# A change to a kernel

A Trainium2 kernel in raw Bass. Each change is traced through the code before it is run; then its result is given, and at the end why.

## The inputs

From the reference program:

~~~python
kernel_name = 'mk_prb_d1_jaxref_r2_1632b0'
~~~

The reference program's inputs, by name, type and shape:

~~~text
L0_attn_x: float32 [8, 1024, 512]
L0_attn_wq: float32 [512, 16, 32]
L0_attn_wk: float32 [512, 16, 32]
L0_attn_wv: float32 [512, 16, 32]
L0_attn_wo: float32 [512, 512]
L0_attn_omega: float32 [128, 32]
L0_attn_ln1_g: float32 [512]
L0_attn_ln1_b: float32 [512]
L0_attn_w1: float32 [512, 2048]
L0_attn_b1: float32 [2048]
L0_attn_w2: float32 [2048, 512]
L0_attn_b2: float32 [512]
L0_attn_ln2_g: float32 [512]
L0_attn_ln2_b: float32 [512]
L0_ffn_W_r: float32 [512, 512]
L0_ffn_W_k: float32 [512, 512]
L0_ffn_W_v: float32 [512, 512]
L0_ffn_mu_r: float32 [512]
L0_ffn_mu_k: float32 [512]
~~~

## The kernel

This version passes the check below. Parts that the changes do not touch are left out, as marked.

~~~python
import concourse.bass as bass
from concourse import mybir
from collections import namedtuple
from contextlib import ExitStack, nullcontext
FP32 = mybir.dt.float32
FP32R = mybir.dt.float32r
ALU = mybir.AluOpType
ACT = mybir.ActivationFunctionType
AX = mybir.AxisListType
P = 128
D = 512
H = 16
KD = D // H
M = 128
FF = 2048
NC = D // P
HC = P // KD
FC = FF // P
KW = KD + 2
TG = 2
GT = TG * P
W = D
KB = 1024
# ... lines 24 to 31 stand in the diff
          ("omegaT_lo", 512), ("ident", 512), ("mu", 32))
ATTEND_LATE = (("sq", 128), ("top", 128), ("below", 128), ("den", 128), ("rden", 128), ("mask", 32), ("n1_stats", 64),
# ... lines 34 to 57 left out
KEYS_OVER = (("wk_hi", "wk_hi", 0), ("wk_lo", "wk_lo", 0), ("wq_hi", "wr_hi", 0), ("wq_lo", "wr_lo", 0),
             ("wv_hi", "wv_hi", 0), ("wv_lo", "wv_lo", 0), ("xT0_hi", "wo_hi", 0), ("xT0_lo", "wo_hi", 4096),
# ... lines 60 to 65 stand in the diff
             ("ident", "ident", 0))
SHARED = (("wk_hi", (P, NC, D), FP32R), ("wk_lo", (P, NC, D), FP32R), ("wr_hi", (P, NC, D), FP32R),
          ("wr_lo", (P, NC, D), FP32R), ("wv_hi", (P, NC, D), FP32R), ("wv_lo", (P, NC, D), FP32R),
# ... lines 69 to 75 stand in the diff
             ("sq", 128), ("top", 128), ("below", 128), ("n0_stats", 64), ("n0_mv", 32), ("n0_base", 32),
             ("n0_negmean", 32), ("n0_power", 32), ("n0_rstd", 32), ("n0_shift", 32))
USCALE = float(KD) ** -0.25
# ... lines 79 to 81 left out
class Scope:
    def __init__(self, nc, name, places=None, shared=()):
        self.nc, self.name, self.places, self.shared, self.sems = nc, name, places, shared, []
    def sbuf_tensor(self, name, shape, dt):
        if name in self.shared:
            return nullcontext(self.shared[name])
        if self.places is None:
            return self.nc.sbuf_tensor(self.name + name, shape, dt)
        return nullcontext(self.nc.alloc_sbuf_tensor_at(self.name + name, shape, dt, offset=self.places[name]))
    def psum_tensor(self, name, shape, dt):
        return self.nc.psum_tensor(self.name + name, shape, dt)
    def sem(self, name):
        self.sems.append(self.nc.alloc_semaphore(self.name + name))
        return self.sems[-1]
def end_of(nc, *scopes):
# ... lines 97 to 103 stand in the diff
    for name, size in tensors:
        places[name] = at
# ... lines 106 to 111 stand in the diff
        self.full = mem.sem(name + "_full")
        self.free = mem.sem(name + "_free")
# ... lines 114 to 116 left out
        self.hi = ctx.enter_context(mem.sbuf_tensor(name + "_hi", shape, FP32R))
# ... lines 118 to 122 left out
def wait(eng, sem, value):
    if isinstance(value, int) and value <= 0:
        return
    eng.wait_ge(sem, value)
def wait_alone(eng, sem, value, passed):
    wait(eng, sem, value)
    eng.sem_inc(passed, 1)
def product(pe, out, stationary, moving, start, stop):
    for n, (a, b) in enumerate(TERMS):
        last = pe.matmul(out, stationary[a], moving[b], start=start and n == 0,
                         stop=stop and n == len(TERMS) - 1)
    return last
# ... lines 135 to 140 left out
def by_group(dram):
    return dram.rearrange("(g t p) d -> g p t d", t=TG, p=P)
# ... lines 143 to 149 left out
def split_weights(mem, ctx, name, weights, stages, banks=(), ident=None):
    loaded = [mem.sem(f"{name}_loaded{s}") for s in range(len(stages))]
# ... lines 152 to 156 left out
    for n, (_, dst, turned) in enumerate(weights):
# ... lines 158 to 167 left out
    def load(sp, part=every):
# ... lines 169 to 173 left out
    def turn(pe, part=every):
# ... lines 175 to 184 left out
    def hi(act, part=every):
        for n, src, dst, fill, _ in steps:
# ... lines 187 to 193 left out
    def lo(dve, part=every):
        for k, (n, src, dst, _, _) in enumerate(steps):
# ... lines 196 to 200 left out
class Norm:
    def __init__(self, mem, ctx, name, eps):
        def sb(n, shape):
            return ctx.enter_context(mem.sbuf_tensor(f"{name}_{n}", shape, FP32))
# ... lines 205 to 234 left out
PE_KEYS_END = (("keys", "kv", 0, -3), ("keys", "turn_x", 1, -1), ("keys", "proj", 0, -2), ("keys", "k", 0, -1), ("keys", "kv", 1, -3),
               ("keys", "k", 1, -1), ("keys", "q", 0, -1), ("keys", "proj", 1, -2), ("keys", "turn_k", 0, -1),
               ("keys", "kv", 2, -3), ("keys", "kv", 3, -3), ("keys", "turn_k", 1, -1), ("keys", "q", 1, -1),
               ("keys", "v", 0, -1), ("keys", "proj", 0, -1), ("keys", "v", 1, -1), ("keys", "kv", 0, -2),
               ("keys", "fold", 0, -3), ("keys", "kv", 1, -2), ("keys", "kv", 2, -2), ("keys", "proj", 1, -1),
# ... lines 240 to 250 stand in the diff
                ("keys", "pk", 1, -1), ("keys", "pk", 2, -1), ("next", "lo", 1, 0), ("keys", "pk", 3, -1),
# ... lines 252 to 256 left out
ACT_KEYS_END = (("keys", "k", 0, -1), ("keys", "exp", 0, -2), ("keys", "exp", 1, -2), ("keys", "exp", 2, -2),
                ("keys", "exp", 3, -2), ("keys", "k", 1, -1), ("keys", "q", 0, -1), ("keys", "exp", 4, -2),
                ("keys", "exp", 5, -2), ("keys", "exp", 6, -2), ("keys", "exp", 7, -2), ("keys", "q", 1, -1), ("keys", "v_out", 0, -1), ("keys", "exp", 0, -1),
# ... lines 260 to 281 stand in the diff
            return ctx.enter_context(mem.sbuf_tensor(name, shape, dt))
        def sem(name):
            return mem.sem(name)
        w = {n: Pair(mem, ctx, "w" + n, [P, NC, D]) for n in "qkv"}
        omT = sb("omegaT", [P, M])
        ident = sb("ident", [P, P])
        om4 = sb("om4", [P, HC * KD])
        xin = sb("xin", [P, TG, D])
        xn = sb("xn", [P, TG, D])
# ... lines 291 to 296 stand in the diff
        v = [sb(f"v_parts{n}", [P, TG, D]) for n in range(2)]
        sq = sb("sq", [P, TG, H])
        top = sb("top", [P, TG, NC, HC])
        below = sb("below", [P, TG, H])
        e = [sb(f"e{t}", [P, NC, HC * M]) for t in range(TG)]
        pk = [sb(f"pk{t}", [P, NC, HC * M]) for t in range(TG)]
# ... lines 303 to 307 left out
        norm = Norm(mem, ctx, "n0", EPS0)
# ... lines 309 to 315 stand in the diff
        feat = [Bank(mem, ctx, f"feat{j}") for j in range(HC)]
        k_bank, q_bank, v_bank = (ring[1], ring[0]), (ring[2], ring[1]), (ring[2], ring[1])
        sp_passed, pool_passed = sem("sp_passed"), sem("pool_passed")
# ... lines 319 to 321 left out
        x_loaded, xn_ready, xn_stored = sem("x_loaded"), sem("xn_ready"), sem("xn_stored")
        x_turned, x_split = sem("x_turned"), sem("x_split")
        k_turned, k_split = sem("k_turned"), sem("k_split")
        kv_full, kv_added = sem("kv_full"), sem("kv_added")
        k_full, k_free = [sem(f"k_full{t}") for t in range(TG)], [sem(f"k_free{t}") for t in range(TG)]
# ... lines 327 to 333 stand in the diff
        e_ready = [sem(f"e_ready{t}") for t in range(TG)]
# ... lines 335 to 341 left out
        for n, src in (("k", wk), ("q", wq), ("v", wv)):
# ... lines 343 to 350 left out
        for n, src in (("k", w_k), ("r", w_r), ("v", w_v), ("o", wo)):
# ... lines 352 to 357 left out
        load_next, turn_next, hi_next, lo_next, next_split, next_through = split_weights(
            mem, ctx, "w2", next_halves, [stage[:, :, :] for stage in next_stages], next_banks, ident)
# ... lines 360 to 371 left out
        def rows(j):
            return slice(j * KD, (j + 1) * KD)
        PE_BODY = [("kv", 0, -1), ("turn_x", 1, 1), ("kv", 1, -1), ("proj", 0, 0), ("k", 0, 1), ("k", 1, 1),
                   ("kv", 2, -1), ("q", 0, 1), ("proj", 1, 0), ("turn_k", 0, 1), ("kv", 3, -1), ("q", 1, 1),
# ... lines 376 to 382 stand in the diff
                    ("v_out", 0, 1), ("fold", 0, -1), ("exp", 6, 0), ("turn_x", 0, 2), ("exp", 7, 0), ("v_out", 1, 1), ("turn_x", 1, 2), ]
        POOL_BODY = [("whole", 0, 1), ("stats", 0, 2), ("z", 0, 0), ("z", 1, 0), ("z", 2, 0), ("z", 3, 0),
                     ("z", 4, 0), ("z", 5, 0), ("z", 6, 0), ("z", 7, 0)]
        SP_BODY = [("x", 0, 2), ("whole", 0, 1), ("sums", 0, -1), ("norm", 0, 2), ("q", 1, 1)]
# ... lines 387 to 393 stand in the diff
                for job, n, lead in order:
# ... lines 395 to 414 left out
        def _(sp):
            for j in range(HC):
                sp.dma_start(om4[:, j * KD:(j + 1) * KD], omega).then_inc(omega_loaded, 16)
            def do(job, n, g, b, i):
# ... lines 419 to 423 left out
                if job == "norm":
                    sp.wait_ge(xn_ready, TG * g + TG)
                    sp.dma_start(xn_g[g], xn[:, :, :]).then_inc(xn_stored, 16)
                if job == "whole":
# ... lines 428 to 436 stand in the diff
                    sp.dma_start(kv_d[b], kv_out[:, :, :].rearrange("p h k -> p (h k)")).then_inc(sums_stored, 16)
            def do_next(job, n):
# ... lines 439 to 450 left out
                    load_next(sp, (n,))
# ... lines 452 to 460 stand in the diff
            sp.wait_ge(xT_stored, 16 * G)
            sp.wait_ge(u_stored, 16 * G)
            sp.wait_ge(sums_stored, 16 * n_batches)
        @block.gpsimd
        def _(pool):
# ... lines 466 to 471 left out
            def do(job, n, g, b, i):
# ... lines 473 to 480 left out
                if job == "z":
# ... lines 482 to 486 left out
                    else:
# ... lines 488 to 492 left out
                        pool.tensor_tensor((z_all if last_of_batch else z_sum)[:, c, :], z_sum[:, c, :], e[t][:, c, :],
                                           ALU.add).then_inc(z_added[t], 1)
            def do_next(job, n):
# ... lines 496 to 502 stand in the diff
                    pool.wait_ge(early.mix_hi, 1)
                    pool.tensor_tensor(mix_next[1][:, :, :], mixed_next[:, :, :], f32(mix_next[0][:, :, :]), ALU.subtract)\
                        .then_inc(early.mix_ready, 1)
# ... lines 506 to 508 left out
        def _(act):
            act.wait_ge(omega_turned, 1)
            act.activation(omT[:, :], turn[:, 0:M], ACT.Copy).then_inc(omega_ready, 1)
            def do(job, n, g, b, i):
# ... lines 513 to 521 left out
                if job == "turn_x":
# ... lines 523 to 526 left out
# ... lines 527 to 534 stand in the diff
                    wait(act, sq_ready[n], g)
                    act.activation(uk[:, n, :], k_bank[n][:, :], ACT.Copy, scale=USCALE)
                    act.activation(squares[n][:, :], k_bank[n][:, :], ACT.Square, scale=USCALE).then_inc(k_free[n], 1)
# ... lines 538 to 562 left out
            def do_next(job, n):
# ... lines 564 to 569 left out
# ... lines 570 to 580 stand in the diff
        def _(dve):
            def do(job, n, g, b, i):
# ... lines 583 to 592 left out
                if job == "turn_k":
# ... lines 594 to 596 left out
                    dve.tensor_copy(kT[:, 2 * n:2 * n + 2, :], turn_halves).then_inc(k_split, 1)
                if job == "sq":
                    dve.wait_ge(k_free[n], g + 1)
# ... lines 600 to 605 stand in the diff
                        dve.wait_ge(feat[j].full, t + 1)
                        dve.tensor_reduce(top[:, n, :, j:j + 1], feat[j].t[:, :].rearrange("p (c m) -> p c m", c=NC),
                                          AX.X, ALU.max).then_inc(top_ready, 1)
# ... lines 609 to 647 left out
        def _(pe):
# ... lines 649 to 652 left out
            def do(job, n, g, b, i):
# ... lines 654 to 674 left out
                if job in ("q", "k", "v"):
# ... lines 676 to 692 left out
                    if job == "v":
# ... lines 694 to 701 stand in the diff
# ... lines 702 to 754 left out
            def do_next(job, n):
                if job == "turn":
                    if n == 0:
                        pe.wait_ge(k_split, 2 * G)
# ... lines 759 to 787 stand in the diff
        def sb(name, shape, dt=FP32):
            return ctx.enter_context(mem.sbuf_tensor(name, shape, dt))
        def sem(name):
            return mem.sem(name)
        w = {n: Pair(mem, ctx, "w" + n, [P, NC, D]) for n in ("k", "r", "v", "o")}
        omT = sb("omegaT", [P, M])
        ident = sb("ident", [P, P])
        mask = sb("mask", [P, NC])
# ... lines 796 to 806 stand in the diff
        mix = [Pair(mem, ctx, f"mix{n}", [P, NC, GT]) for n in range(2)]
# ... lines 808 to 814 stand in the diff
# ... lines 815 to 818 left out
        raw = sb("raw", [P, NC, 2 * GT])
# ... lines 820 to 822 left out
        oT = Pair(mem, ctx, "oT", [P, NC, GT])
        norm = Norm(mem, ctx, "n1", EPS1)
# ... lines 825 to 831 stand in the diff
        sp_passed = sem("sp_passed")
        mask_made, pick_ready = sem("mask_made"), sem("pick_ready")
# ... lines 834 to 842 stand in the diff
# ... lines 843 to 848 left out
        below_turned, belowT_ready = sem("below_turned"), sem("belowT_ready")
        e_ready = [sem(f"e_ready{j}") for j in range(HC)]
        den_stored, den_loaded, rden_ready = sem("den_stored"), sem("den_loaded"), sem("rden_ready")
        rden_stored, rep_loaded, o_ready = sem("rden_stored"), sem("rep_loaded"), sem("o_ready")
        oT_hi, oT_ready = sem("oT_hi"), sem("oT_ready")
        part_loaded, part_made, part_hi = sem("part_loaded"), sem("part_made"), sem("part_hi")
# ... lines 855 to 879 stand in the diff
# ... lines 880 to 891 left out
        def sync(sp):
            load_kv(sp, 0)
            for dst, src in ((gain[:, :], row_on_all(ln1_g, D)), (offset[:, :], row_on_all(ln1_b, D))):
# ... lines 895 to 905 stand in the diff
                if job == "kv":
                    wait_alone(sp, kvz_ready, 2 * b + 2, sp_passed)
# ... lines 908 to 995 left out
        def scalar(act):
            def exps(cc, j, g):
# ... lines 998 to 1012 stand in the diff
                        wait(act, feat[j].full, 4 * g)
                    act.activation(belowT[:, :], turn[:, 0:GT], ACT.Copy).then_inc(belowT_ready, 1)
# ... lines 1015 to 1064 left out
            act.activation(pick[:, :, :], mask[:, :].unsqueeze(2).broadcast_to([P, NC, M]), ACT.Copy).then_inc(pick_ready, 1)
            run(act, do, ACT_BODY)
# ... lines 1067 to 1076 stand in the diff
                    for c in range(NC):
# ... lines 1078 to 1087 left out
                if job == "top":
                    for j in range(HC):
                        dve.wait_ge(feat[j].full, 4 * g + n + 1)
# ... lines 1091 to 1100 stand in the diff
                    wait(dve, below_turned, g)
# ... lines 1102 to 1141 left out
        def tensor(pe):
# ... lines 1143 to 1173 stand in the diff
                if job == "feat":
                    for c in range(2):
                        cols = slice(c * GT, (c + 1) * GT)
# ... lines 1177 to 1183 stand in the diff
                                pe.wait_ge(pick_ready, 1)
# ... lines 1185 to 1231 left out
                    last.then_inc(out_full[n], 1)
# ... lines 1233 to 1239 stand in the diff
    G = n_groups
    x_g, y_g, r_g, out_g = by_group(x), by_group(y_d), by_group(r_d), by_group(out)
    NH = FC // 2
    HB = 4
    NQ = 3
    Q = D // 2
    mem = Scope(nc, "ffn_", places)
    ctx = ExitStack()
    with ctx:
        def sb(name, shape, dt=FP32):
            return ctx.enter_context(mem.sbuf_tensor(name, shape, dt))
        def sem(name):
            return mem.sem(name)
# ... lines 1253 to 1272 left out
        turn = [Bank(mem, ctx, f"turn{n}") for n in range(2)]
        sums = [result[0].t, hidden[2].t, hidden[3].t, result[1].t]
        sp_passed = sem("sp_passed")
# ... lines 1276 to 1297 left out
        loaded = [sem(f"w3_loaded{n}") for n in range(len(stages))]
# ... lines 1299 to 1306 left out
        DVE_BODY = [("w1", 1, 0), ("hs", 1, 0), ("stats", 0, -1), ("w1", 2, 0), ("hs", 2, 0), ("w1", 3, 0), ("hs", 3, 0),
                    ("final", 0, -1), ("yb", 0, 0), ("w1", 4, 0), ("hs", 4, 0), ("w1", 5, 0), ("hs", 5, 0), ("base", 0, 0),
                    ("w1", 6, 0), ("hs", 6, 0),
                    ("turn", 0, 1), ("w1", 7, 0), ("hs", 7, 0), ("w1", 0, 1), ("hs", 0, 1), ("end", 0, 0)]
        POOL_BODY = [("end", 0, 0)]
        SP_BODY = [("t", 2, 0), ("t", 3, 0), ("t", 4, 0), ("end", 0, -1), ("base", 0, 0), ("t", 5, 0), ("t", 6, 0),
                   ("t", 7, 0), ("t", 0, 1), ("t", 1, 1)]
# ... lines 1314 to 1324 left out
        def room(n):
            return ((left.k_full, G), (left.r_full, G), (left.r_full, G), (left.out_full, G), (left.num_full, NC * G),
                    (left.num_full, NC * G), (left.wo_full, G), (left.wo_full, G))[n]
# ... lines 1328 to 1335 stand in the diff
                    if n == 0:
                        sp.wait_ge(left.mix_full, 2 * G)
# ... lines 1338 to 1388 left out
        def gpsimd(pool):
            norm.init(pool)
# ... lines 1391 to 1397 stand in the diff
                                       ALU.add).then_inc(yb_ready, 1)
# ... lines 1399 to 1592 left out
        def tensor(pe):
            def do(job, n, g):
# ... lines 1595 to 1621 left out
                if job == "w2" and g == 0:
                    pe.wait_ge(h_ready[n % HB], n // HB + 1)
                    pe.wait_ge(w_split, 2 * n + 2)
# ... lines 1625 to 1631 stand in the diff
# ... lines 1632 to 1708 left out
def performer_and_gated_block(nc, x, wq, wk, wv, wo, omega, ln1_g, ln1_b, w1, b1, w2, b2, ln2_g, ln2_b,
                              w_r, w_k, w_v, mu_r, mu_k, out):
    B, S, _ = x.shape
    n_groups = B * S // GT
    rows = [B * S, D]
    x_rows = x.rearrange("b s d -> (b s) d")
# ... lines 1715 to 1721 stand in the diff
    places, alone = lay_out(SBUF_START, *ATTEND)
# ... lines 1723 to 1729 left out
    scope = Scope(nc, "early_")
    early = Early(scope, *[scope.sem(name) for name in Early._fields[1:]])
    shared = {name: nc.alloc_sbuf_tensor_at("shared_" + name, list(shape), dt, offset=places[name])
              for name, shape, dt in SHARED}
    keys_pass(nc, keys_places, shared, early, wo, w_r, w_k, w_v, mu_r, mu_k, x_rows, wq, wk, wv, omega, xn_d, xT_d, u_d, kv_d,
              B, S // GT)
    den_d = nc.dram_tensor("den_d", [n_groups, HC, NC, GT], FP32, kind="Internal").ap()
    rden_d = nc.dram_tensor("rden_d", [n_groups, HC, NC, GT], FP32, kind="Internal").ap()
    part_d = nc.dram_tensor("part_d", [FC // 2, P, 4, 2, D // 2], FP32, kind="Internal").ap()
    attend, left, ident = attend_pass(nc, places, shared, early, ln1_g, ln1_b, w2, xn_d, xT_d, u_d, kv_d, y_d, r_d, den_d,
                                      rden_d, part_d, B, S // GT)
# ... lines 1741 to 1745 left out
        for where, job, n, g in order:
# ... lines 1747 to 1801 left out
~~~

## The check

Each version is built for the chip and then run in the instruction-level simulator with its race detector on. The run must end, and the outputs must be finite and agree with the reference within bounds. A version can fail by a data race, a semaphore race, a deadlock, NaN or inf, wrong values, a read of memory that it has not written, or a refusal by the build. The simulator fills memory that was never written with NaN and refuses most reads of bytes that still belong to an earlier tile. The race detector takes semaphore waits and drains, with what follows from them, as order. Queue order serves between TensorE's matmuls and transposes, except in the row-tile case below; on another engine it does not order a compute instruction's write after an earlier compute instruction's read, whatever the distance. It also counts as data races, when nothing orders them, two engines on one PSUM bank and 32-partition quadrant, reads included; two matmuls from different row tiles of one tiling mode into one bank and quadrant; and two Pool instructions in which different Q7 cores both read or both write the same 16 partitions, the cores being counted from each operand's start partition. A wait on an engine's compute instruction covers its earlier compute instructions. Most reads of SBUF or PSUM bytes last written under another tensor's name are refused, padding included.

## Change 1, to the kernel above

~~~diff
--- before.py
+++ after.py
@@ -24,8 +24,8 @@
 SBUF_START, SBUF_END = 16512, 229344
 ATTEND = (("wk_hi", 8192), ("wk_lo", 8192), ("wr_hi", 8192), ("wr_lo", 8192), ("mix0_hi", 4096), ("mix0_lo", 4096),
           ("mix1_hi", 4096), ("mix1_lo", 4096), ("wv_hi", 8192), ("wv_lo", 8192), ("kvz_hi", 8192), ("kvz_lo", 8192),
-          ("pT0_hi", 2048), ("pT0_lo", 2048), ("pT1_hi", 2048), ("pT1_lo", 2048), ("pT2_hi", 2048), ("pT2_lo", 2048),
-          ("pT3_hi", 2048), ("pT3_lo", 2048), ("wo_hi", 8192), ("wo_lo", 8192), ("raw", 8192), ("oT_hi", 4096),
+          ("pT0_hi", 2048), ("pT0_lo", 2048), ("pT1_hi", 2048), ("pT1_lo", 2048), ("pT2_hi", 2048), ("pT3_hi", 2048),
+          ("sq_all", 4096), ("wo_hi", 8192), ("wo_lo", 8192), ("raw", 8192), ("oT_hi", 4096),
           ("oT_lo", 4096), ("diff", 4096), ("mixed", 4096), ("xTf", 4128), ("uq", 4096), ("act_k20", 2048),
           ("act_k21", 2048), ("qT", 4096), ("qT_lo", 4096), ("ka_hi", 4096), ("ka_lo", 4096), ("gate", 4096),
           ("squares", 2048), ("pick", 2048), ("o", 4096), ("xb", 4096), ("y", 4096), ("omegaT", 512),
@@ -60,6 +60,7 @@
              ("xT1_hi", "wo_lo", 0), ("xT1_lo", "wo_lo", 4096), ("xin", "gate", 0), ("xn", "xb", 0),
              ("xT_whole", "y", 0), ("uq", "diff", 0), ("uk", "mixed", 0), ("squares0", "xTf", 0),
              ("squares1", "xTf", 2048), ("v_parts0", "uq", 0), ("v_parts1", "ka_hi", 0), ("kT", "qT", 0),
+             ("uq_turned", "o", 0), ("q_squares0", "act_k20", 0), ("q_squares1", "act_k21", 0),
              ("e0", "kvz_hi", 0), ("e1", "kvz_lo", 0), ("pk0", "pT0_hi", 0),
              ("pk1", "raw", 0), ("kv_sum0", "mix1_hi", 0),
              ("kv_sum1", "squares", 0), ("omegaT", "omegaT", 0),
@@ -69,7 +70,7 @@
           ("wo_hi", (P, NC, D), FP32R), ("wo_lo", (P, NC, D), FP32R), ("mix0_hi", (P, NC, GT), FP32R),
           ("mix0_lo", (P, NC, GT), FP32R), ("qT", (P, NC, GT), FP32),
           ("xTf", (P, NC, 1 + GT), FP32), ("mu", (P, 2, NC), FP32), ("diff", (P, NC, GT), FP32),
-          ("mixed", (P, NC, GT), FP32), ("uq", (P, TG, D), FP32), ("gate", (P, TG, D), FP32),
+          ("mixed", (P, NC, GT), FP32), ("sq_all", (P, 32, TG, H), FP32), ("gate", (P, TG, D), FP32),
           ("xb", (P, TG, D), FP32), ("y", (P, TG, D), FP32), ("omegaT", (P, M), FP32),
           ("ident", (P, P), FP32))
 KEYS_LATE = (("z_sum", 8192), ("z_all", 8192), ("kv_out", 2176), ("fold_z", 512), ("om4", 512),
@@ -97,7 +98,7 @@
     nc.all_engine_barrier()
     nc.clear_and_free_semaphores([s for scope in scopes for s in scope.sems])
     nc.all_engine_barrier()
-Early = namedtuple("Early", "scope q_loaded x_loaded mu_loaded carried diff_ready mix_full mix_hi mix_ready q_turned q_split")
+Early = namedtuple("Early", "scope q_loaded x_loaded mu_loaded carried diff_ready mix_full mix_hi mix_ready")
 Programs = namedtuple("Programs", "sync gpsimd scalar vector tensor scope")
 def lay_out(at, *tensors):
     places = {}
@@ -106,6 +107,12 @@
         at += size
     assert at <= SBUF_END
     return places, at
+def tile_of(cols, t):
+    return cols.rearrange("p (n t) -> p t n", t=TG)[:, t]
+def load_turned(sp, dst, src, loaded):
+    for b in range(HC):
+        sp.dma_start(dst[b * KD:(b + 1) * KD, :, :].rearrange("p c (a n) -> p c a n", a=HC),
+                     src.rearrange("(a i) (c b) n -> b i c a n", a=HC, b=HC)[b]).then_inc(loaded, 16)
 class Bank:
     def __init__(self, mem, ctx, name):
         self.t = ctx.enter_context(mem.psum_tensor(name, [P, W], FP32))
@@ -240,11 +247,12 @@
                ("keys", "kv", 3, -2), ("keys", "fold", 0, -2), ("next", "turn", 0, 0), ("next", "turn", 1, 0),
                ("next", "turn", 2, 0), ("next", "turn", 3, 0), ("keys", "kv", 0, -1), ("next", "turn", 4, 0),
                ("keys", "kv", 1, -1), ("next", "turn", 5, 0), ("keys", "kv", 2, -1), ("keys", "kv", 3, -1),
-               ("next", "turn_q", 0, 0), ("keys", "fold", 0, -1), ("next", "turn_q", 1, 0))
+               ("keys", "fold", 0, -1))
 DVE_KEYS_END = (("keys", "top", 0, -2), ("keys", "kv", 0, -3), ("keys", "sq", 0, -1), ("keys", "kv", 1, -3),
                 ("keys", "top", 1, -2), ("keys", "turn_k", 0, -1), ("keys", "kv", 2, -3), ("keys", "sq", 1, -1),
                 ("keys", "pk", 0, -2), ("keys", "pk", 1, -2), ("keys", "pk", 2, -2), ("next", "first", 0, 0),
-                ("keys", "kv", 3, -3), ("keys", "turn_k", 1, -1), ("keys", "pk", 3, -2), ("keys", "pk", 4, -2),
+                ("keys", "kv", 3, -3), ("keys", "turn_k", 1, -1), ("keys", "turn_q", 0, -1), ("keys", "turn_q", 1, -1),
+                ("keys", "sq_q", 0, -1), ("keys", "sq_q", 1, -1), ("keys", "pk", 3, -2), ("keys", "pk", 4, -2),
                 ("keys", "top", 0, -1), ("keys", "kv", 0, -2), ("keys", "pk", 5, -2),
                 ("keys", "pk", 6, -2), ("keys", "pk", 7, -2), ("keys", "kv", 1, -2), ("keys", "kv", 2, -2),
                 ("keys", "top", 1, -1), ("keys", "pk", 0, -1), ("next", "lo", 0, 0),
@@ -260,22 +268,22 @@
                 ("keys", "exp", 1, -1), ("keys", "exp", 2, -1), ("keys", "exp", 3, -1), ("keys", "v_out", 1, -1), ("keys", "fold", 0, -3), ("keys", "fold", 0, -2), ("next", "hi", 0, 0), ("keys", "exp", 4, -1),
                 ("keys", "exp", 5, -1), ("next", "hi", 1, 0), ("keys", "exp", 6, -1), ("next", "hi", 2, 0), ("keys", "exp", 7, -1),
                 ("next", "hi", 3, 0), ("next", "hi", 4, 0), ("next", "hi", 5, 0),
-                ("next", "hi", 6, 0), ("next", "mix", 0, 0), ("next", "turn_q", 0, 0), ("keys", "fold", 0, -1),
-                ("next", "hi", 7, 0), ("next", "turn_q", 1, 0))
+                ("next", "hi", 6, 0), ("next", "mix", 0, 0), ("keys", "fold", 0, -1),
+                ("next", "hi", 7, 0))
 POOL_KEYS_END = (("keys", "z", 0, -2), ("keys", "z", 1, -2), ("keys", "z", 2, -2), ("keys", "z", 3, -2),
                  ("keys", "z", 4, -2), ("keys", "z", 5, -2), ("keys", "z", 6, -2), ("keys", "z", 7, -2),
                  ("keys", "whole", 0, -1), ("keys", "z", 0, -1), ("keys", "z", 1, -1), ("keys", "z", 2, -1),
                  ("keys", "z", 3, -1), ("keys", "z", 4, -1), ("keys", "z", 5, -1), ("keys", "z", 6, -1),
                  ("keys", "z", 7, -1), ("next", "diff", 0, 0), ("next", "mix", 0, 0))
 SP_KEYS_END = (("next", "w", 0, 0), ("keys", "q", 1, -1), ("next", "x", 0, 0), ("next", "mu", 0, 0),
-               ("next", "w", 1, 0), ("keys", "whole", 0, -1), ("next", "uq", 0, 0), ("next", "w", 2, 0),
-               ("next", "w", 3, 0), ("keys", "sums", 0, -3), ("keys", "sums", 0, -2), ("next", "w", 4, 0),
+               ("next", "w", 1, 0), ("keys", "whole", 0, -1), ("next", "w", 2, 0),
+               ("next", "w", 3, 0), ("next", "q", 0, 0), ("keys", "sums", 0, -3), ("keys", "sums", 0, -2), ("next", "w", 4, 0),
                ("next", "w", 5, 0), ("next", "w", 6, 0), ("next", "w", 7, 0), ("keys", "sums", 0, -1))
 def keys_pass(nc, places, shared, early, wo, w_r, w_k, w_v, mu_r, mu_k, x, wq, wk, wv, omega, xn_d, xT_d, u_d, kv_d, n_batches, groups_per_batch):
     G = n_batches * groups_per_batch
     GB = groups_per_batch
-    x_g, xn_g, u_g = by_group(x), by_group(xn_d), by_group(u_d)
-    mem = Scope(nc, "keys_", places, {name: shared[name] for name in ("omegaT", "ident")})
+    x_g, xn_g = by_group(x), by_group(xn_d)
+    mem = Scope(nc, "keys_", places, {name: shared[name] for name in ("omegaT", "ident", "sq_all")})
     ctx = ExitStack()
     with ctx:
         def sb(name, shape, dt=FP32):
@@ -291,6 +299,9 @@
         xT = [Pair(mem, ctx, f"xT{n}", [P, NC, GT]) for n in range(2)]
         xT_whole = sb("xT_whole", [P, NC, GT])
         uq = sb("uq", [P, TG, D])
+        uq_turned = sb("uq_turned", [P, H, KD, TG])
+        q_squares = [sb(f"q_squares{t}", [P, D]) for t in range(TG)]
+        sq_all = sb("sq_all", [P, 32, TG, H])
         uk = sb("uk", [P, TG, D])
         squares = [sb(f"squares{t}", [P, D]) for t in range(TG)]
         kT = sb("kT", [P, NC, GT])
@@ -309,7 +320,7 @@
         w_next = {n: (shared[f"w{n}_hi"], shared[f"w{n}_lo"]) for n in ("k", "r", "v", "o")}
         qT_next, mix_next = shared["qT"], (shared["mix0_hi"], shared["mix0_lo"])
         xT_next, mu_next = shared["xTf"], shared["mu"]
-        diff_next, mixed_next, uq_next = shared["diff"], shared["mixed"], shared["uq"]
+        diff_next, mixed_next = shared["diff"], shared["mixed"]
         ring = [ctx.enter_context(mem.psum_tensor(f"ring{n}", [P, W], FP32)) for n in range(3)]
         turn = ctx.enter_context(mem.psum_tensor("turn", [P, W], FP32))
         turn_halves = turn[:, :].rearrange("p (a n) -> p a n", a=2)
@@ -327,7 +338,7 @@
         q_full, q_free = [sem(f"q_full{t}") for t in range(TG)], [sem(f"q_free{t}") for t in range(TG)]
         v_full, v_free = [sem(f"v_full{t}") for t in range(TG)], [sem(f"v_free{t}") for t in range(TG)]
         fold_made, folded, fold_out = sem("fold_made"), sem("folded"), sem("fold_out")
-        xT_hi, u_stored = sem("xT_hi"), sem("u_stored")
+        xT_hi, u_turned, u_stored, q_sq_ready = sem("xT_hi"), sem("u_turned"), sem("u_stored"), sem("q_sq_ready")
         xT_whole_ready, xT_stored = sem("xT_whole_ready"), sem("xT_stored")
         sq_ready = [sem(f"sq_ready{t}") for t in range(TG)]
         top_ready, below_ready = sem("top_ready"), sem("below_ready")
@@ -376,7 +387,7 @@
                    ("turn_k", 1, 1), ("v", 0, 1), ("fold", 0, -1), ("turn_x", 0, 2), ("v", 1, 1)]
         DVE_BODY = [("kv", 0, -1), ("top", 0, 0), ("stats", 0, 2), ("kv", 1, -1), ("kv", 2, -1), ("top", 1, 0),
                     ("turn_k", 0, 1), ("pk", 0, 0), ("pk", 1, 0), ("kv", 3, -1), ("turn_k", 1, 1), ("pk", 2, 0),
-                    ("pk", 3, 0), ("pk", 4, 0), ("sq", 0, 1), ("sq", 1, 1), ("pk", 5, 0),
+                    ("pk", 3, 0), ("pk", 4, 0), ("sq", 0, 1), ("sq", 1, 1), ("turn_q", 0, 1), ("turn_q", 1, 1), ("sq_q", 0, 1), ("sq_q", 1, 1), ("pk", 5, 0),
                     ("turn_x", 0, 2), ("pk", 6, 0), ("turn_x", 1, 2), ("pk", 7, 0)]
         ACT_BODY = [("k", 0, 1), ("exp", 0, 0), ("exp", 1, 0), ("exp", 2, 0), ("exp", 3, 0), ("k", 1, 1),
                     ("norm", 0, 2), ("q", 0, 1), ("exp", 4, 0), ("q", 1, 1), ("exp", 5, 0),
@@ -387,7 +398,7 @@
         HEAD = [("x", 0, 0), ("stats", 0, 0), ("weights", 0, 0), ("norm", 0, 0), ("turn_x", 0, 0), ("turn_x", 1, 0),
                 ("x", 0, 1), ("whole", 0, 0), ("weights", 1, 0), ("k", 0, 0), ("weights", 2, 0), ("k", 1, 0),
                 ("stats", 0, 1), ("sq", 0, 0), ("q", 0, 0), ("norm", 0, 1), ("sq", 1, 0), ("q", 1, 0),
-                ("turn_k", 0, 0), ("turn_k", 1, 0), ("v", 0, 0), ("v_out", 0, 0), ("v", 1, 0), ("v_out", 1, 0),
+                ("turn_k", 0, 0), ("turn_k", 1, 0), ("turn_q", 0, 0), ("turn_q", 1, 0), ("sq_q", 0, 0), ("sq_q", 1, 0), ("v", 0, 0), ("v_out", 0, 0), ("v", 1, 0), ("v_out", 1, 0),
                 ("turn_x", 0, 1), ("turn_x", 1, 1)]
         def run(eng, do, order, head=HEAD):
             def body(g, b, i):
@@ -428,9 +439,8 @@
                     wait_alone(sp, xT_whole_ready, g + 1, sp_passed)
                     sp.dma_start(xT_d[g], xT_whole[:, :, :]).then_inc(xT_stored, 16)
                 if job == "q" and n == 1:
-                    for t in range(TG):
-                        sp.wait_ge(q_free[t], g + 1)
-                    sp.dma_start(u_g[g], uq[:, :, :]).then_inc(u_stored, 16)
+                    wait_alone(sp, u_turned, TG * g + TG, sp_passed)
+                    sp.dma_start(u_d[g], uq_turned[:, :, :, :].rearrange("p b j t -> p b (j t)")).then_inc(u_stored, 16)
                 if job == "sums":
                     b = (g + 1) // GB - 1
                     wait_alone(sp, fold_out, NC * b + NC, sp_passed)
@@ -452,9 +462,11 @@
                 if job == "x":
                     sp.wait_ge(early.carried, 1)
                     sp.dma_start(xT_next[:, :, 1:1 + GT], xT_d[0]).then_inc(early.x_loaded, 16)
-                if job == "uq":
-                    sp.wait_ge(kv_full, NC * (G - 1))
-                    sp.dma_start(uq_next[:, :, :], u_g[0]).then_inc(early.q_loaded, 16)
+                if job == "q":
+                    for j in range(HC):
+                        sp.wait_ge(feat[j].full, TG * G)
+                    sp.wait_ge(u_stored, 16)
+                    load_turned(sp, qT_next, u_d[0], early.q_loaded)
             run(sp, do, SP_BODY)
             last_groups(do, do_next, SP_KEYS_END)
             sp.wait_ge(xn_stored, 16 * G)
@@ -496,7 +508,7 @@
                 if job == "diff":
                     pool.wait_ge(early.carried, 1)
                     pool.wait_ge(early.x_loaded, 16)
-                    pool.wait_ge(u_stored, 16 * G)
+                    pool.wait_ge(u_turned, TG * G)
                     pool.tensor_tensor(diff_next[:, :, :], xT_next[:, :, 1:1 + GT], xT_next[:, :, 0:GT], ALU.subtract)\
                         .then_inc(early.diff_ready, 1)
                 if job == "mix":
@@ -527,8 +539,10 @@
                     act.activation(xT[i % 2].hi[:, 2 * n:2 * n + 2, :], by_half(turn_of(g, n)), ACT.Copy).then_inc(xT_hi, 1)
                 if job == "q":
                     act.wait_ge(q_full[n], g + 1)
-                    wait(act, u_stored, 16 * g)
-                    act.activation(uq[:, n, :], q_bank[n][:, :], ACT.Copy, scale=USCALE).then_inc(q_free[n], 1)
+                    wait(act, u_turned, TG * (g - 1) + n + 1)
+                    act.activation(uq[:, n, :], q_bank[n][:, :], ACT.Copy, scale=USCALE)
+                    wait(act, q_sq_ready, TG * (g - 1) + n + 1)
+                    act.activation(q_squares[n][:, :], q_bank[n][:, :], ACT.Square, scale=USCALE).then_inc(q_free[n], 1)
                 if job == "k":
                     act.wait_ge(k_full[n], g + 1)
                     wait(act, k_turned, 2 * g)
@@ -570,11 +584,6 @@
                 if job == "mix":
                     act.wait_ge(early.mix_full, 1)
                     act.activation(mix_next[0][:, :, :], mixed_next[:, :, :], ACT.Copy).then_inc(early.mix_hi, 1)
-                if job == "turn_q":
-                    act.wait_ge(early.q_turned, n + 1)
-                    for j in range(HC):
-                        act.wait_ge(feat[j].full, TG * G)
-                    act.activation(qT_next[:, 2 * n:2 * n + 2, :], turn_halves, ACT.Copy).then_inc(early.q_split, 1)
             run(act, do, ACT_BODY)
             last_groups(do, do_next, ACT_KEYS_END)
         @block.vector
@@ -600,6 +609,14 @@
                     wait(dve, below_ready, TG * (g - 1) + n + 1)
                     dve.tensor_reduce(sq[:, n, :], squares[n][:, :].rearrange("p (h k) -> p h k", h=H), AX.X,
                                       ALU.add).then_inc(sq_ready[n], 1)
+                if job == "turn_q":
+                    dve.wait_ge(q_free[n], g + 1)
+                    wait(dve, u_stored, 16 * g)
+                    dve.transpose(uq_turned[:, :, :, n], uq[:, n, :].rearrange("p (b k) -> p b k", k=KD)).then_inc(u_turned, 1)
+                if job == "sq_q":
+                    dve.wait_ge(q_free[n], g + 1)
+                    dve.tensor_reduce(sq_all[:, g, n, :], q_squares[n][:, :].rearrange("p (h k) -> p h k", h=H), AX.X,
+                                      ALU.add).then_inc(q_sq_ready, 1)
                 if job == "top":
                     t = TG * g + n
                     for j in range(HC):
@@ -694,8 +711,11 @@
                         bank, full = v_bank[n], v_full[n]
                         pe.wait_ge(q_free[n], g + 1)
                     for c in range(NC):
-                        last = product(pe, bank[:, :], xT[i % 2][:, c, n * P:(n + 1) * P], w[job][:, c, :],
-                                       start=c == 0, stop=c == NC - 1)
+                        if job == "q":
+                            tile = [tile_of(part, n) for part in xT[i % 2][:, c, :]]
+                        else:
+                            tile = xT[i % 2][:, c, n * P:(n + 1) * P]
+                        last = product(pe, bank[:, :], tile, w[job][:, c, :], start=c == 0, stop=c == NC - 1)
                     last.then_inc(full, 1)
                 if job == "proj":
                     pe.wait_ge(k_split, 2 * g + 2)
@@ -759,29 +779,18 @@
                         pe.wait_ge(fold_out, pieces_before(G - 1))
                         pe.wait_ge(v_free[1], G)
                     turn_next(pe, (n,))
-                if job == "turn_q":
-                    pe.wait_ge(early.q_loaded, 16)
-                    if n == 0:
-                        pe.wait_ge(next_split, next_through[5])
-                    else:
-                        pe.wait_ge(early.q_split, 1)
-                    for c in range(2):
-                        for t in range(TG):
-                            last = pe.transpose(turn[:, c * GT + t * P:c * GT + (t + 1) * P],
-                                                uq_next[:, t, (2 * n + c) * P:(2 * n + c + 1) * P], ident[:, :])
-                    last.then_inc(early.q_turned, 1)
             run(pe, do, PE_BODY, HEAD[:-1])
             last_groups(do, do_next, PE_KEYS_END)
     end_of(nc, mem)
 AttendLeft = namedtuple("AttendLeft", "mix_full mix_ready carried k_full r_full out_full out_free wo_full wo_free num_full "
-                        "num_free o_ready squared sq_ready q_turned q_split belowT_ready feat_full feat_free ka_ready "
+                        "num_free o_ready belowT_ready feat_full feat_free ka_ready "
                         "r_stored y_stored part_stored")
 def attend_pass(nc, places, shared, early, ln1_g, ln1_b, w2, xn_d, xT_d, u_d, kv_d, y_d, r_d,
                 den_d, rden_d, part_d, n_batches, groups_per_batch):
     G = n_batches * groups_per_batch
     GB = groups_per_batch
     S = GB * GT
-    xn_g, u_g, y_g, r_g = by_group(xn_d), by_group(u_d), by_group(y_d), by_group(r_d)
+    xn_g, y_g, r_g = by_group(xn_d), by_group(y_d), by_group(r_d)
     mem = Scope(nc, "attend_", places, shared)
     ctx = ExitStack()
     with ctx:
@@ -796,11 +805,10 @@
         pick = sb("pick", [P, NC, M], FP32R)
         gain, offset = sb("gain", [P, D]), sb("offset", [P, D])
         mu = sb("mu", [P, 2, NC])
-        uq = sb("uq", [P, TG, D])
+        sq_all = sb("sq_all", [P, 32, TG, H])
         xb = sb("xb", [P, TG, D])
         y = sb("y", [P, TG, D])
-        squares = sb("squares", [P, D])
-        qT = sb("qT", [P, NC, GT])
+        qT = [sb(name, [P, NC, GT]) for name in ("qT", "uq")]
         xT = sb("xTf", [P, NC, 1 + GT])
         diff = sb("diff", [P, NC, GT])
         mixed = sb("mixed", [P, NC, GT])
@@ -808,7 +816,6 @@
         act_k2 = [sb(f"act_k2{n}", [P, 2, GT]) for n in range(2)]
         ka = Pair(mem, ctx, "ka", [P, NC, GT])
         gate = sb("gate", [P, TG, D])
-        sq = sb("sq", [P, TG, NC, HC])
         top = sb("top", [P, TG, NC, HC])
         below = sb("below", [P, TG, H])
         below_parts = sb("below_parts", [P, TG, HC, 2, H], FP32R)
@@ -825,7 +832,6 @@
         part = sb("part", [P, 4, D // 2])
         part_out = [sb("part_out", [P, 3, 2, D // 2], FP32R), sb("part_last", [P, 1, 2, D // 2], FP32R)]
         turn = ctx.enter_context(mem.psum_tensor("turn", [P, W], FP32))
-        turn_halves = turn[:, :].rearrange("p (a n) -> p a n", a=2)
         feat = [Bank(mem, ctx, f"feat{j}") for j in range(HC)]
         num = Bank(mem, ctx, "num")
         gated = [Bank(mem, ctx, f"gated{t}") for t in range(TG)]
@@ -834,9 +840,7 @@
         consts_loaded = sem("consts_loaded")
         q_loaded, x_loaded, xb_loaded = early.q_loaded, early.x_loaded, sem("xb_loaded")
         kv_loaded = sem("kv_loaded")
-        q_turned, q_split = early.q_turned, early.q_split
         kvz_cleared, kvz_ready = sem("kvz_cleared"), sem("kvz_ready")
-        squared, sq_ready = sem("squared"), sem("sq_ready")
         carried, diff_ready = early.carried, early.diff_ready
         mix_full, mix_hi, mix_ready = early.mix_full, early.mix_hi, early.mix_ready
         act_k2_ready, ka_hi, ka_ready = sem("act_k2_ready"), sem("ka_hi"), sem("ka_ready")
@@ -855,25 +859,25 @@
         part_ready, part_stored = sem("part_ready"), sem("part_stored")
         y_ready, gained, offsets, y_stored = sem("y_ready"), sem("gained"), sem("offsets"), sem("y_stored")
         PE_BODY = [("max", 0, 0), ("num", 3, -1), ("k", 0, 0), ("max", 1, 0), ("k", 1, 0), ("r", 0, 0),
-                   ("below", 0, 0), ("feat", 0, 0), ("turn_q", 0, 1), ("r", 1, 0), ("out", 0, 0), ("feat", 1, 0),
-                   ("num", 0, 0), ("out", 1, 0), ("num", 1, 0), ("turn_q", 1, 1), ("wo", 0, -1), ("wo", 1, -1),
+                   ("below", 0, 0), ("feat", 0, 0), ("r", 1, 0), ("out", 0, 0), ("feat", 1, 0),
+                   ("num", 0, 0), ("out", 1, 0), ("num", 1, 0), ("wo", 0, -1), ("wo", 1, -1),
                    ("num", 2, 0)]
-        DVE_BODY = [("top", 0, 0), ("top", 1, 0), ("recip", 0, -1), ("below", 0, 0), ("mix", 0, 1), ("exp", 0, 0), ("o", 0, -1), ("out", 0, 0), ("sq", 0, 1), ("sq", 1, 1),
+        DVE_BODY = [("top", 0, 0), ("top", 1, 0), ("recip", 0, -1), ("below", 0, 0), ("mix", 0, 1), ("exp", 0, 0), ("o", 0, -1), ("out", 0, 0),
                     ("out", 1, 0), ("mix", 1, 1), ("hi", 1, 0), ("wo", 0, -1), ("wo", 1, -1),
                     ("stats", 0, -1),
                    ("part_lo", 0, 0)]
         ACT_BODY = [("num", 3, -1), ("norm", 0, -2), ("k", 0, 0), ("k", 1, 0), ("below", 0, 0), ("kv", 0, 0),
-                    ("r", 0, 0), ("exp", 0, 0), ("sq", 0, 1), ("mix", 0, 1), ("r", 1, 0), ("oT", 0, -1),
-                    ("num", 0, 0), ("turn_q", 0, 1), ("sq", 1, 1), ("exp", 1, 0), ("num", 1, 0), ("turn_q", 1, 1), ("mix", 1, 1), ("num", 2, 0),
+                    ("r", 0, 0), ("exp", 0, 0), ("mix", 0, 1), ("r", 1, 0), ("oT", 0, -1),
+                    ("num", 0, 0), ("exp", 1, 0), ("num", 1, 0), ("mix", 1, 1), ("num", 2, 0),
                    ("part_hi", 0, 0)]
         POOL_BODY = [("diff", 0, 1), ("k", 0, 0), ("k", 1, 0), ("norm", 0, -2), ("mix", 0, 1), ("oT", 0, -1),
                      ("stats", 0, -1), ("mix", 1, 1),
                    ("part_sums", 0, 0)]
-        SP_BODY = [("load_x", 0, 1), ("den_store", 0, -1), ("den_load", 0, -1), ("rden_store", 0, -1),
-                   ("rep_load", 0, -1), ("store_y", 0, -2), ("xb", 0, -1), ("store_r", 0, 0), ("sq", 1, 1),
+        SP_BODY = [("load_x", 0, 1), ("q", 0, 1), ("den_store", 0, -1), ("den_load", 0, -1), ("rden_store", 0, -1),
+                   ("rep_load", 0, -1), ("store_y", 0, -2), ("xb", 0, -1), ("store_r", 0, 0),
                    ("kv", 0, 0),
                    ("part_load", 0, 0), ("part_store", 0, 0)]
-        HEAD = [("sq", 0), ("mix", 1), ("sq", 1)]
+        HEAD = [("mix", 1)]
         OF_BATCH = {"kv": 0, "part_load": 0, "part_sums": 0, "part_hi": 1, "part_lo": 2, "part_store": 3}
         def run(eng, do, order):
             def body(g, b, i):
@@ -895,11 +899,10 @@
                 with nc.allow_non_contiguous_dma(reason="one vector of the model width"):
                     sp.dma_start(dst, src).then_inc(consts_loaded, 16)
             def do(job, n, g, b, i):
-                if job == "sq" and n == 1:
-                    sp.wait_ge(q_turned, 2 * g + 2)
-                    wait_alone(sp, squared, TG * g + TG, sp_passed)
-                    if not (isinstance(g, int) and g == G - 1):
-                        sp.dma_start(uq[:, :, :], u_g[g + 1]).then_inc(q_loaded, 16)
+                if job == "q":
+                    for j in range(HC):
+                        wait(sp, feat[j].full, 4 * (g - 1))
+                    load_turned(sp, qT[g % 2], u_d[g], q_loaded)
                 if job == "load_x":
                     wait_alone(sp, carried, g + 1, sp_passed)
                     sp.dma_start(xT[:, :, 1:1 + GT], xT_d[g]).then_inc(x_loaded, 16)
@@ -998,15 +1001,6 @@
                 act.wait_ge(feat[j].full, 4 * g + 3 + cc)
                 act.activation(feat[j].t[:, :], feat[j].t[:, :], ACT.Exp).then_inc(e_ready[j], 1)
             def do(job, n, g, b, i):
-                if job == "sq":
-                    act.wait_ge(q_loaded, 16 * g + 16)
-                    wait(act, sq_ready, TG * g + n)
-                    act.activation(squares[:, :], uq[:, n, :], ACT.Square).then_inc(squared, 1)
-                if job == "turn_q":
-                    act.wait_ge(q_turned, 2 * g + n + 1)
-                    for j in range(HC):
-                        wait(act, feat[j].full, 4 * g - 1 + n)
-                    act.activation(qT[:, 2 * n:2 * n + 2, :], turn_halves, ACT.Copy).then_inc(q_split, 1)
                 if job == "below":
                     act.wait_ge(below_turned, g + 1)
                     for j in range(HC):
@@ -1067,10 +1061,6 @@
             return do
         def vector(dve):
             def do(job, n, g, b, i):
-                if job == "sq":
-                    dve.wait_ge(squared, TG * g + n + 1)
-                    dve.tensor_reduce(sq[:, n, :, :], squares[:, :].rearrange("p (c h k) -> p c h k", c=NC, h=HC), AX.X,
-                                      ALU.add).then_inc(sq_ready, 1)
                 if job == "mix":
                     dve.wait_ge(diff_ready, g + 1)
                     wait(dve, mix_ready, 2 * g + n)
@@ -1091,10 +1081,9 @@
                         dve.tensor_reduce(top[:, n, :, j:j + 1], feat[j].t[:, :].rearrange("p (c m) -> p c m", c=NC),
                                           AX.X, ALU.max).then_inc(feat[j].free, 1)
                 if job == "below":
-                    dve.wait_ge(sq_ready, TG * g + TG)
                     for j in range(HC):
                         dve.wait_ge(feat[j].free, 4 * g + 2)
-                    dve.scalar_tensor_tensor(out=below[:, :, :], in0=sq[:, :, :, :].rearrange("p t c h -> p t (c h)"),
+                    dve.scalar_tensor_tensor(out=below[:, :, :], in0=sq_all[:, g, :, :],
                                              scalar=-0.5, in1=top[:, :, :, :].rearrange("p t c h -> p t (c h)"),
                                              op0=ALU.mult, op1=ALU.subtract).then_inc(below_chain, 1)
                     dve.wait_ge(below_chain, 3 * g + 1)
@@ -1143,31 +1132,21 @@
             def rows(j):
                 return slice(j * KD, (j + 1) * KD)
             def do(job, n, g, b, i):
-                if job == "turn_q":
-                    pe.wait_ge(q_loaded, 16 * g + 16)
-                    wait(pe, q_split, 2 * g + n)
-                    if n == 0:
-                        wait(pe, belowT_ready, g)
-                    for c in range(2):
-                        for t in range(TG):
-                            last_turn = pe.transpose(turn[:, c * GT + t * P:c * GT + (t + 1) * P],
-                                                     uq[:, t, (2 * n + c) * P:(2 * n + c + 1) * P], ident[:, :])
-                    last_turn.then_inc(q_turned, 1)
                 if job == "max":
-                    pe.wait_ge(q_split, 2 * g + 2)
+                    pe.wait_ge(q_loaded, 64 * g + 64)
                     for c in range(NC):
                         for j in range(HC):
                             if c == 0:
                                 wait(pe, feat[j].free, 4 * g + n)
-                            last = pe.matmul(feat[j].t[:, c * M:(c + 1) * M], qT[rows(j), c, n * P:(n + 1) * P],
+                            last = pe.matmul(feat[j].t[:, c * M:(c + 1) * M], tile_of(qT[g % 2][rows(j), c, :], n),
                                              omT[rows(j), :], start=True, stop=True)
                             if c == NC - 1:
                                 last.then_inc(feat[j].full, 1)
                 if job == "below":
                     pe.wait_ge(below_chain, 3 * g + 3)
-                    pe.wait_ge(q_split, 2 * g + 2)
-                    for t in range(TG):
-                        last_turn = pe.transpose(turn[:, t * P:(t + 1) * P],
+                    wait(pe, belowT_ready, g)
+                    for t in range(TG):
+                        last_turn = pe.transpose(tile_of(turn[:, 0:GT], t),
                                                  f32(below_parts[:, t, :, :, :]).rearrange("p q s h -> p (q s h)"),
                                                  ident[:, :])
                     last_turn.then_inc(below_turned, 1)
@@ -1177,7 +1156,7 @@
                         for j in range(HC):
                             if c == 0:
                                 pe.wait_ge(feat[j].free, 4 * g + 2 + n)
-                            pe.matmul(feat[j].t[:, cols], omT[rows(j), :], qT[rows(j), 2 * n + c, :], start=True, stop=False)
+                            pe.matmul(feat[j].t[:, cols], omT[rows(j), :], qT[g % 2][rows(j), 2 * n + c, :], start=True, stop=False)
                         if c == 0 and n == 0:
                             pe.wait_ge(belowT_ready, g + 1)
                             if isinstance(g, int) and g == 0:
@@ -1233,7 +1212,7 @@
             run(pe, do, PE_BODY)
             return do
         left = AttendLeft(mix_full, mix_ready, carried, k_full[1], r_full[1], out_full[1], out_free, wo_full[1], wo_free,
-                          num.full, num.free, o_ready, squared, sq_ready, q_turned, q_split, belowT_ready,
+                          num.full, num.free, o_ready, belowT_ready,
                           [f.full for f in feat], [f.free for f in feat], ka_ready, r_stored, y_stored, part_stored)
         return Programs(sync, gpsimd, scalar, vector, tensor, mem), left, ident
 def feed_forward_pass(nc, places, left, ident, x, w1, b1, w2, b2, ln2_g, ln2_b, y_d, r_d, part_d, out, n_groups):
@@ -1328,8 +1307,8 @@
         def sync(sp):
             def do(job, n, g):
                 if job == "y" and g == 0:
-                    sp.wait_ge(left.q_turned, 2 * G)
-                    sp.wait_ge(left.squared, TG * G)
+                    for j in range(HC):
+                        sp.wait_ge(left.feat_full[j], 4 * G)
                     sp.wait_ge(left.y_stored, 16)
                     sp.dma_start(y[:, :, :], y_g[0]).then_inc(y_loaded, 16)
                 if job == "weights":
@@ -1391,7 +1370,6 @@
             def do(job, n, g):
                 if job == "base" and g == 0:
                     pool.wait_ge(consts_loaded, 16 * 4)
-                    pool.wait_ge(left.sq_ready, TG * G)
                     pool.wait_ge(left.feat_full[HC - 1], 4 * G)
                     pool.wait_ge(y_loaded, 16 * g + 16)
                     pool.tensor_tensor(yb[:, :, :], y[:, :, :], bias2[:, :].unsqueeze(1).broadcast_to([P, TG, D]),
@@ -1625,7 +1603,6 @@
                     for t in range(TG):
                         if n == 0:
                             pe.wait_ge(left.belowT_ready, G)
-                            pe.wait_ge(left.q_split, 2 * G)
                             pe.wait_ge(left.num_free, NC * G)
                         for a in range(2):
                             last = product(pe, result[t].t[:, :], hT[n % HB][:, a, t * P:(t + 1) * P],
@@ -1715,7 +1692,7 @@
     out_rows = out.rearrange("b s d -> (b s) d")
     xn_d = nc.dram_tensor("xn_d", rows, FP32, kind="Internal").ap()
     xT_d = nc.dram_tensor("xT_d", [n_groups, P, NC, GT], FP32, kind="Internal").ap()
-    u_d = nc.dram_tensor("u_d", rows, FP32, kind="Internal").ap()
+    u_d = nc.dram_tensor("u_d", [n_groups, P, H, KD * TG], FP32, kind="Internal").ap()
     y_d = nc.dram_tensor("y_d", rows, FP32, kind="Internal").ap()
     r_d = nc.dram_tensor("r_d", rows, FP32, kind="Internal").ap()
     kv_d = nc.dram_tensor("kv_d", [B, P, H * KW], FP32, kind="Internal").ap()
~~~

### Trace

1. The diff, hunk by hunk.
 - ATTEND drops `pT2_lo` and `pT3_lo` (2 x 2048 B) and adds `sq_all` (4096 B).
 - KEYS_OVER places `uq_turned` on `o`, and `q_squares0` and `q_squares1` on `act_k20` and `act_k21`. SHARED swaps `uq` for `sq_all`.
 - `Early` loses `q_turned` and `q_split`. `tile_of` and `load_turned` are new.
 - In the keys pass, PE and ACT lose `turn_q`; DVE gains `turn_q` and `sq_q`; SP swaps `uq` for `q`, which loads `qT_next` from `u_d[0]`.
 - New semaphores are `u_turned` and `q_sq_ready`. `u_d` becomes [n_groups, P, H, 64].
 - The PE `q` job uses alternate columns as its token tile.
 - In the attend pass, `qT` becomes two buffers, SP gains `("q", 0, 1)`, the `sq` and `turn_q` jobs go, `max` waits `64 * g + 64`, and `below` transposes into alternate columns.
 - In feed-forward, waits on removed semaphores go, and `y` waits on `feat_full`.

2. Layout of q. `tile_of` takes columns 2m+t, so `uq[m, t, :]` is token 2m+t. The Trainium skill's VectorE page says the engine transposes 32x32 blocks only. With m = 32a+j and feature 32b+i, the value lands in `uq_turned[32a+i, b, j, t]`. In `load_turned`, source row (a i), head 4c+b and column n = 2j+t go to `dst[32b+i, c, 64a+2j+t]`. That token index is 2(32a+j)+t, and the feature is 32(4c+b)+i. For a=1, j=3, t=1 the token is 71 on both sides. The layout is right.

3. Do the consumers agree? `max` takes `tile_of(..., n)`, so top row m of tile n is token 2m+n, as in `sq_all[:, g, n, :]`. `below` transposes tile t into columns 2m+t of `turn[:, 0:GT]`, which restores token order for `feat` beside `qT[g % 2]`. The strided fp32 PSUM output stays within one bank. Values agree.

4. Space and names. ATTEND gives up 4096 B and takes 4096 B, so its sum is unchanged. `sq_all` is 32 x 2 x 16 x 4 = 4096 B. Both scopes resolve it through `shared`, so the keys write and the attend read use one name. `pk0` needs 8192 B from `pT0_hi` and ends at the end of `pT1_lo`, before `sq_all`. The users of the removed pT places stand in omitted lines.

5. Reuse in the keys pass. Does ACT overwrite `uq` before the transpose has read it? `wait(act, u_turned, TG * (g - 1) + n + 1)`: for g=1, n=0 it waits 1, for g=G-1, n=1 it waits 2G-2, each being the earlier group's matching turn. `q_squares` is closed the same way by `q_sq_ready`. `uq_turned` is rewritten only after `wait(dve, u_stored, 16 * g)`. Pool writes `diff`, which lies over `uq`, after `u_turned` reaches TG*G. These close.

6. Can the new DVE jobs deadlock? In the body, `turn_q 1` needs ACT `q 1`, which stands after `exp 4`; DVE has `pk 4` before `turn_q`, and of ACT's jobs `pk 4` needs only `exp 4`. In the end list, ACT `q 1` follows `exp 7` of group -2, while DVE still owes `pk 3` of -2; an exp of -2 overwrites what `pk` of -3 read, which is done. No cycle appears.

7. Load of group 0's q. `qT` lies under `kT`. SP waits `feat[j].full` at TG*G for all j, the last reads of `kT`, then `u_stored` 16, which is store 0, since DVE orders store 1 after it. Four DMAs each add 16 to `early.q_loaded`, giving 64. The data is ordered here. Who waits for the 64? The keys `turn_q` jobs that waited on `q_loaded` are removed, and the printed end of SP waits only on `xn_stored`, `xT_stored`, `u_stored` and `sums_stored`. So no wait on `q_loaded` itself stands between the load and the start of the attend pass.

8. Load of group 1's q. In attend body 0, SP runs `("q", 0, 1)` with g=1: `wait(sp, feat[j].full, 4 * (g - 1))` is a wait on 0 and vanishes. SP then issues four more DMAs on the same `q_loaded`. Meanwhile PE `max` of group 0 waits `q_loaded` 64. Can that be met by increments of load 1? The Trainium skill's DMA page says a DMA's engines finish independently, that completion is not FIFO per issuing engine, and that two DMAs in flight sharing one semaphore can satisfy a wait before the first has landed. No wait of SP on `q_loaded` stands before load 1: `load_x` before it waits on `carried`, which follows the x path rather than q.

9. A middle trip, g=5: SP waits `feat[j].full` 16, meaning groups 0 to 3 are finished, which shows 64*4 of `q_loaded`. That wait does not show that load 4 has landed when load 5 is issued. PE's wait for group 4 is 320, and SP's wait on `feat[j].full` alone would leave it reachable by 256 plus a mixture of loads 4 and 5. SP's `store_r` one body earlier implies only `max` of group 3. For SP's wait on `feat[j].full` alone, the last trip, g=G-1, is alike. The old code issued the next load only after `wait_ge(q_turned, 2 * g + 2)`, whose PE work itself had waited on the current load; that order went with the removed block.

10. Is the destination itself safe? Load g goes to `qT[g % 2]`, last read by group g-2's `feat`, and `4 * (g - 1)` covers that. So the double buffer is sound against overwriting; only the shared count is exposed.

11. Remaining places. `below` waits `belowT_ready` at g before rewriting `turn`, closing against ACT's read. Feed-forward's `feat_full` 4*G covers the last `qT` reads. `qT[g % 2]` needs a plain integer g; the body of `run` is omitted.

12. Weighing. Layout, buffers and queue orders close. What likely stays open is `q_loaded`: two loads in flight on one semaphore, with PE's wait of 64 reachable by increments from either, already at groups 0 and 1. A detector that takes only waits and drains as order should report a semaphore race; the same gap also leaves PE's read of `qT` weakly ordered, but the count is met first. The forecast is a semaphore race.

Verdict before the run: it fails with a semaphore race (chance of passing: 27 in 100).

### Result

The version failed with a semaphore race.

~~~text
SemaphoreRace: PE (I-31819) waits for semaphore $100 early_q_loaded >= 128, which can be met by SP (I-14847) (incremented it to 80), SP (I-14848) (incremented it to 96), SP (I-14849) (incremented it to 112), SP (I-14850) (incremented it to 128) and also by SP (I-14866) (incremented it to 144), SP (I-14867) (incremented it to 160), SP (I-14868) (incremented it to 176), SP (I-14869) (incremented it to 192): on hardware the wait may pass after either.
~~~

## Trying a fix

Steps 8 and 9 found this. PE's `max` wait for `early_q_loaded` >= 128 is group 1's; SP's load 1 raises it to 128, load 2 to 192. SP must wait `64 * g` before issuing load g, which also covers the handover from the keys pass.

~~~diff
--- before.py
+++ after.py
@@ -903,4 +903,5 @@
                     for j in range(HC):
                         wait(sp, feat[j].full, 4 * (g - 1))
+                    sp.wait_ge(q_loaded, 64 * g)
                     load_turned(sp, qT[g % 2], u_d[g], q_loaded)
                 if job == "load_x":
~~~

Loads 0 to g-1 add exactly 64 * g, and SP issues load g only once all of that has arrived. Its increments therefore follow those that PE's wait for the earlier group counts. The awaited DMAs are already issued and need nothing further from SP, so no cycle arises. The remaining risk is a second fault in reused places, mainly in feed-forward or omitted lines, that this report hid. Chance of passing: 80 in 100.

The patched version passed the check.

The pass confirms that the added wait closes the reported race; the patched version was not run on a chip. It cures the fault. It gives up the overlap of loads 1 and 2: load g is now issued only after load g-1 has landed, and SP's later jobs wait too. "SP must wait `64 * g`" is too strong: waiting for `feat[j].full` at `4 * (g - 1) + 1`, after `max` of group g-1 has passed its wait, would also order the increments.

## Why change 1 failed

The deciding rule is on the Trainium skill's DMA page: when two DMAs in flight share a semaphore, a wait can pass before the first has fully landed. An uncounted increment is safe when ordered after the wait, or after the counted increments. Before the change, SP's `sq` job supplied the first order through `q_turned`. Without either order, a chip could read stale `qT` (not run).

The trace in hindsight. The forecast before the first run was right, and steps 8 and 9 decided it: the loads share a count, and SP's wait reaches back only to group g-2.

Step 8's pair of loads 0 and 1, and with it step 12's "already at groups 0 and 1", is not confirmed, for the message names loads 1 and 2. Load 0 is issued in the keys pass, before the `nc.all_engine_barrier()` calls of `end_of`; whether those cover it is not printed. Step 9's pattern, taken at g=2, gives the reported pair.

Step 6's claim about what `exp` overwrites and step 9's remark on `store_r` rest on left-out lines. The weakly ordered read of `qT` in step 12 is the same gap, and the patched version closes it. That version's pass also settles the deadlock doubt of step 6, for the simulator only.

To carry over. When a change lets the next load start earlier, check whether the loads share one completion semaphore. Sharing is safe where the later load's increments are ordered after the wait, or after the increments that the wait counts; a wait that protects the buffer slot need not give either order.
